# A change to a kernel

A Trainium2 kernel in raw Bass. Each change is traced through the code before it is run; then its result is given, and at the end why.

## The inputs

The reference program's inputs, by name, type and shape:

~~~text
L0_attn_hidden_states: float32 [2, 1024, 256]
L0_attn_Wx: float32 [128, 256]
L0_attn_bx: float32 [128]
L0_attn_Wz: float32 [512, 256]
L0_attn_bz: float32 [512]
L0_attn_conv_w: float32 [512, 1, 4]
L0_attn_conv_b: float32 [512]
L0_attn_WB: float32 [128, 256]
L0_attn_WC: float32 [512, 256]
L0_attn_Wdt_down: float32 [128, 256]
L0_attn_Wdt: float32 [512, 128]
L0_attn_bdt: float32 [512]
L0_attn_A_log: float32 [512, 16]
L0_attn_D: float32 [512]
L0_attn_Wout: float32 [256, 512]
L0_attn_bout: float32 [256]
L0_ffn_gate_kernel: float32 [256, 8]
L0_ffn_w0_kernel: float32 [8, 256, 512]
L0_ffn_w1_kernel: float32 [8, 256, 512]
L0_ffn_wo_kernel: float32 [8, 512, 256]
L0_c: float32 [2, 256]
L0_wmod: float32 [256, 1536]
~~~

## The kernel

This version passes the check below. Parts that the changes do not touch are left out, as marked.

~~~python
import itertools
from contextlib import ExitStack
import numpy as np
import concourse.bass as bass
from concourse import mybir
F32 = mybir.dt.float32
BF16 = mybir.dt.bfloat16
U32 = mybir.dt.uint32
I32 = mybir.dt.int32
ALU = mybir.AluOpType
ACT = mybir.ActivationFunctionType
AX = mybir.AxisListType
P = 128
NB = 2
L = 1024
DM = 256
DIN = 512
DXB = 128
DS = 16
DC = 4
NE = 8
MLP = 512
T = NB * L
NT = T // P
NTB = L // P
KD = DM // P
CH = DIN // P
HF = 512
BLK = P // DS
NG = NB * CH
GS = NG * DS
HC = P // DS
HB = P // (DIN // DXB) // DS
PARTS = 3
KM = MLP // P
LAG = 4
RC = 4
HR = 4
PR = 2
SHARED = (2, 6, 10, 14)
OWN = DS - len(SHARED)
NS = (2 * T - NE) // P + NE
EPS = 1e-5
XW = DM + 5
BX, CB, BDT, DD, BZ, CW, AL = 0, CH, 2 * CH, 3 * CH, 4 * CH, 5 * CH, 5 * CH + CH * DC
NCOL = AL + DIN // BLK
CI8, CIS, CYW, CTRI = P, P + NE, P + NE + NS, P + NE + NS + 2 * P - BLK
SPAIRS = (NS - 3) // 2
RT = T + P
XR = NE * RT + 8 * P
NQ = 4
TQ = NT // NQ
assert NS % 2 and NS - T * 2 // P <= 8
def adaln_mamba_moe(nc, x, cols, rows, consts, sels, cT, wmod, wx, wz, wB, wC, wdd, wdt, wout, gate, w0, w1, wo, out):
    ctx = ExitStack()
    with ctx:
        def sb(name, shape, dt=F32):
            return ctx.enter_context(nc.sbuf_tensor(name, shape, dt))
        def sem(name):
            return ctx.enter_context(nc.semaphore(name))
        xs_dram = nc.dram_tensor("expert_in_scratch", (XR, XW), F32, kind="Internal").ap()
        rows_dram = nc.dram_tensor("mod_rows_scratch", (NB, 4 * DM), F32, kind="Internal").ap()
        B_dram = nc.dram_tensor("B_parts_scratch", (NG, PARTS, 32, L), BF16, kind="Internal").ap()
        A_dram = nc.dram_tensor("A_scratch", (DIN, DS), F32, kind="Internal").ap()
        C_dram = nc.dram_tensor("C_scratch", (NB * DIN, L), F32, kind="Internal").ap()
        du_dram = nc.dram_tensor("du_scratch", (NG, P, L), F32, kind="Internal").ap()
        PS = ctx.enter_context(nc.psum_tensor("PS", [P, 8, HF], F32))
        x_tok = sb("x_tok", [P, NT, DM])
        hT = sb("hT", [P, KD, T])
        uT = sb("uT", [P, NB * CH, L])
# ... lines 71 to 78 left out
        iota_s = sb("iota_s", [P, NS])
# ... lines 80 to 82 left out
        since = sb("since", [P, 1])
# ... lines 84 to 88 left out
        wout_sb = sb("wout_sb", [P, CH, DM])
        wout0 = sb("wout0", [P, CH, DM])
# ... lines 91 to 104 left out
        Y = sb("Y", [P, NB * CH * L])
        POOL = 2 * NE * KD * MLP + NT * XW
        pool = sb("pool", [P, POOL])
        def carve(area, size):
            at = [0]
            def take(n, dt=F32):
                words = n if dt is not BF16 else n // 2
                a = area[:, at[0]:at[0] + words]
                at[0] += words
                assert at[0] <= size, at[0]
                return a if dt is F32 else a.bitcast(dt)
            return take
# ... lines 117 to 161 left out
        h2row = take(NT * XW).rearrange("p (t n) -> p t n", t=NT)
# ... lines 163 to 213 left out
        sel_done, stk_free = sem("sel_done"), sem("stk_free")
        stk_in, crep_in = [sem("stk_in0"), sem("stk_in1")], [sem(f"crep_in{h}") for h in range(RC)]
        brep_mm, exp_done, dbu_done, ud_done = sem("brep_mm"), sem("exp_done"), sem("dbu_done"), sem("ud_done")
        spread_in, shared_done = sem("spread_in"), sem("shared_done")
        scan_done, prod_done, ysum_done, yev_done = sem("scan_done"), sem("prod_done"), sem("ysum_done"), sem("yev_done")
        d_done, zero_rows, xs_zeroed, z_mm, sz_done = (sem(n) for n in ("d_done", "zero_rows", "xs_zeroed", "z_mm", "sz_done"))
        folded, gated, bout_done = (sem(n) for n in ("folded", "gated", "bout_done"))
        regated = sem("regated")
        o_mm, x2_step, stat2_done, aggr2_done, rstd2_done, centred = (
            sem(n) for n in ("o_mm", "x2_step", "stat2_done", "aggr2_done", "rstd2_done", "centred"))
        h2_rows, h2_mm, h2_done, g_mm = (sem(n) for n in ("h2_rows", "h2_mm", "h2_done", "g_mm"))
        route_step, gap_done, ex_done, max_done, index_done, picked, rank_mm, rank_read, count_mm = (
            sem(n) for n in ("route_step", "gap_done", "ex_done", "max_done", "index_done", "picked", "rank_mm", "rank_read", "count_mm"))
        w01_in, wo_in, sent, xg_in = sem("w01_in"), sem("wo_in"), sem("sent"), [sem("xg_in0"), sem("xg_in1")]
        xT_mm, xT_done, h0_mm, h01_mm, sil_done, inter_done = (sem(n) for n in ("xT_mm", "xT_done", "h0_mm", "h01_mm", "sil_done", "inter_done"))
        iT_mm, iT_done, oe_mm, yo_done = (sem(n) for n in ("iT_mm", "iT_done", "oe_mm", "yo_done"))
        x2_out, noted, meta_done, gsel_done, yo_free, added = (sem(n) for n in ("x2_out", "noted", "meta_done", "gsel_done", "yo_free", "added"))
        col_in = sem("col_in")
        ident_by_in, wdt_in, wz_in, placed_w = (sem(n) for n in ("ident_by_in", "wdt_in", "wz_in", "placed_w"))
        placed, tails_known = sem("placed"), sem("tails_known")
        def by_place(rows):
            return rows.rearrange("(h b) n -> b h n", h=HC)
        def owned_to(k):
            return k - shared_to(k)
        def shared_to(k):
            return sum(j < k for j in SHARED)
        def pair(bank):
            return PS[:, bank:bank + 2, :].rearrange("p a n -> p (a n)")
        x_dram = x.rearrange("(t p) n -> p t n", p=P)
        out_dram = out.rearrange("(t p) n -> p t n", p=P)
        block = ctx.enter_context(nc.Block())
        @block.sync
        def _(sp):
            wmod_rows = wmod.rearrange("(k p) n -> p k n", p=P)
            def x_rows(q):
                sp.dma_start(x_tok[:, 4 * q:4 * q + 4, :], x_dram[:, 4 * q:4 * q + 4, :]).then_inc(x_in[q], 16)
            sp.dma_start(wmod_sb[:, :, 0:2 * DM], wmod_rows[:, :, 0:2 * DM]).then_inc(wmod_col_in, 16)
            x_rows(0)
# ... lines 252 to 261 left out
            for c in range(CH):
                sp.dma_start(wout_sb[:, c, :], by_place(wout[P * c:P * c + P, :])).then_inc(w_in, 16)
            sp.wait_ge(acol_turned, 1)
            sp.dma_start(A_dram.rearrange("(n k) s -> n (k s)", k=BLK), aturn).then_inc(acol_out, 16)
# ... lines 266 to 280 left out
            def C_to_dram(b, c):
                sp.wait_ge(C_copied, b * CH + c + 2)
                sp.dma_start(C_dram[b * DIN + c * P:b * DIN + c * P + P, :], C_st[:, c % 2, :]).then_inc(C_out[c % 2], 16)
            def taps_of(c):
                for k in range(DC):
                    sp.dma_start(taps[P // DC * k:P // DC * (k + 1), c % 2, :],
                                 x_pad[P // CH * c:P // CH * (c + 1), k:k + L]).then_inc(taps_in[c % 2], 16)
            def du_to_dram(g):
                sp.wait_ge(du_made, g + 1)
                sp.dma_start(du_dram[g], du_st[g % 2]).then_inc(du_out[g % 2], 16)
# ... lines 291 to 315 left out
            def B_of(g2, r):
                sp.dma_start(stk[0:PARTS * 32, r, :],
                             B_dram[bass.ds(g2 * 2 + r, 1)].rearrange("g a i n -> (g a i) n")).then_inc(stk_in[r], 16)
            def du_of(g2, r):
                sp.dma_start(du[:, r, :], du_dram[bass.ds(g2 * 2 + r, 1)].rearrange("g p n -> (g p) n")).then_inc(du_in[r], 16)
            def w0_of(e):
                sp.wait_ge(exp_done, DS * (e + 1))
                sp.dma_start(w0_sb[:, e], w0[e].rearrange("(k p) n -> p k n", p=P)).then_inc(w01_in, 16)
            def C_of(g2, last):
                for r in range(2):
                    for k in range(DS):
                        sp.wait_ge(prod_done, g2 * (2 * DS) + (r * DS + k + 1))
                        sp.dma_start(crep[:, k % RC, :],
                                     C_dram.rearrange("(h s) n -> h s n", s=DS)[bass.ds((g2 * 2 + r) * HC, HC), k, :]
                                     .unsqueeze(0).broadcast_to([DS, HC, L])).then_inc(crep_in[k % RC], 16)
                        if last and k in (3, 7, 11):
                            w0_of(3 * r + k // 4)
# ... lines 333 to 335 left out
                        if k == DS // 2 + 2 and not (last and r == 1):
                            sp.wait_ge(scan_done, g2 * (2 * DS) + (r * DS + 2))
                            du_of(g2 + r, 1 - r)
            sp.wait_ge(z_mm, 1)
# ... lines 340 to 346 left out
            C_of(NG // 2 - 1, True)
            sp.wait_ge(ysum_done, RC + NG * DS)
            w0_of(NG - 2)
            w0_of(NG - 1)
# ... lines 351 to 355 left out
            for q in range(NQ):
                tiles = slice(TQ * q, TQ * q + TQ)
                sp.wait_ge(x2_step, TQ * q + TQ)
                sp.dma_start(out_dram[:, tiles, :], x_tok[:, tiles, :]).then_inc(x2_out, 16)
            sp.wait_ge(tails_known, 1)
            for e in range(NE):
# ... lines 362 to 364 left out
            sp.wait_ge(xs_zeroed, 16 * (NE + 1))
            sp.wait_ge(sent, 16 * 2 * NT)
            def row_of(slot):
                return sp.value_load(rtab[0:1, bass.ds(slot, 1)], min_val=0, max_val=XR - P)
            def rows_in(first, r):
                sp.dma_start(xg[:, r, :], xs_dram[bass.ds(first, P), :]).then_inc(xg_in[r], 16)
# ... lines 371 to 383 left out
        def _(pe):
# ... lines 385 to 422 left out
                def project(bank, k_chunks, w, rhs, done):
                    for half in range(2):
                        for k in range(k_chunks):
                            m = pe.matmul(PS[:, bank + half, :], w(k), rhs(k, half), start=k == 0, stop=k == k_chunks - 1)
                    m.then_inc(done, 1)
                def h_cols(k, half):
                    return hT[:, k, bass.ds(b * L + half * HF, HF)]
                def x_of():
                    pe.wait_ge(h_done, NB * 4)
                    pe.wait_ge(u_done, b * CH + 2)
                    project(2, KD, lambda k: wx_sb[:, k, :], h_cols, x_mm)
                def conv(c):
                    pe.wait_ge(taps_in[c % 2], b * (64 * CH // 2) + (16 + 64 * (c // 2 + 1)))
                    pe.wait_ge(u_done, b * CH + (c + 1))
                    if c == 1:
                        pe.wait_ge(xpad_done, b + 1)
                    project(2 * (c % 2), 1, lambda k: w_conv[:, c, :],
                            lambda k, half: taps[:, c % 2, HF * half:HF * half + HF], conv_mm)
                def dd_of():
                    pe.wait_ge(dt_free, b * CH + 1)
                    project(4, KD, lambda k: wdd_sb[:, k, :], h_cols, six_mm)
                def B_of():
                    pe.wait_ge(C_copied, b * CH + 1)
                    project(6, KD, lambda k: wB_sb[:, k, :], h_cols, six_mm)
                def dt_of(c):
                    pe.wait_ge(dt_free, b * CH + (c + 1))
                    if c == 0:
                        pe.wait_ge(placed_w, 1)
                    project(4, 1, lambda k: wdt_sb[:, P * c:P * c + P],
                            lambda k, half: dtd[:, HF * half:HF * half + HF], dt_mm)
                def C_of(c):
                    if c == 0:
                        pe.wait_ge(wC_in, 16)
                        pe.wait_ge(six_copied, b * 2 + 2)
                    else:
                        pe.wait_ge(C_copied, b * CH + (c + 1))
                    project(6, KD, lambda k: wC_sb[:, k, P * c:P * c + P], h_cols, C_mm)
# ... lines 460 to 489 left out
            def front(g2, r, k):
                n = g2 * (2 * DS) + (r * DS + k + 1)
                if k == 0:
                    pe.wait_ge(stk_in[r], g2 * 16 + 16)
                if k - 1 in SHARED:
                    pe.wait_ge(spread_in, g2 * (2 * len(SHARED)) + (r * len(SHARED) + shared_to(k)))
                else:
                    pe.wait_ge(dbu_done, g2 * (2 * OWN) + (r * OWN + owned_to(k) + 1))
                for half in range(2):
                    m = pe.matmul(PS[:, 4 + half, :], sel[0:PARTS * 32, k, :], stk[0:PARTS * 32, r, HF * half:HF * half + HF],
                                  start=True, stop=True)
                m.then_inc(brep_mm, 1)
                if k == DS - 1:
                    pe.wait_ge(brep_mm, n)
                    pe.sem_inc(stk_free, 1)
            def back(g2, r, k):
                if k == 0:
                    pe.wait_ge(yev_done, g2 * 2 + (r + 1))
                    pe.wait_ge(ud_done, g2 * 2 + (r + 1))
                    for half in range(2):
                        pe.matmul(PS[:, 6 + half, :], ident[:, :],
                                  uT[:, bass.ds(g2 * 2 + r, 1), HF * half:HF * half + HF].rearrange("p c n -> p (c n)"),
                                  start=True, stop=False)
                pe.wait_ge(prod_done, g2 * (2 * DS) + (r * DS + k + 1 + RC))
                for half in range(2):
                    m = pe.matmul(PS[:, 6 + half, :], ident[:, :], prod[:, k % PR, HF * half:HF * half + HF],
                                  start=False, stop=k == DS - 1)
                m.then_inc(ysum_done, 1)
            def outward_y(t):
                b, at = t // NTB, t % NTB * P
                if t == 0:
                    pe.wait_ge(folded, 2)
                    pe.wait_ge(gated, CH)
                if t in (0, 2):
                    pe.wait_ge(scan_done, 2 + NG * DS - (t == 0))
                if t == NTB:
                    pe.wait_ge(gated, CH * NB)
                if t >= 4:
                    pe.wait_ge(x2_step, t - 3)
                for k in range(CH):
                    m = pe.matmul(PS[:, t % 4, 0:DM], uT[:, b * CH + k, at:at + P], (wout0, wout_sb)[b][:, k, :],
                                  start=k == 0, stop=k == CH - 1)
                m.then_inc(o_mm, 1)
            def blocks_of(g2, last):
                for r in range(2):
                    for k in range(DS):
                        if k + LAG < DS:
                            front(g2, r, k + LAG)
                        elif r == 0 or not last:
                            front(g2 + r, 1 - r, k + LAG - DS)
                        if last and r == 1 and k == DS - 2:
                            outward_y(0)
                            outward_y(1)
                        elif last and r == 1 and k == DS - 1:
                            outward_y(2)
                        back(g2, r, k)
            for k in range(LAG):
                front(0, 0, k)
            with pe.Fori(0, NG // 2 - 1) as g2:
                blocks_of(g2, False)
            blocks_of(NG // 2 - 1, True)
            def turn_h2(t):
                pe.wait_ge(h2_rows, t + 1)
                if t >= 2:
                    pe.wait_ge(h2_done, t - 1)
                for k in range(KD):
                    m = pe.transpose(PS[:, 4 + t % 2, P * k:P * k + P], h2row[:, t, P * k:P * k + P], ident[:, :])
                m.then_inc(h2_mm, 1)
            def logits(t):
                q, i = t // TQ, t % TQ
                pe.wait_ge(h2_done, t + 1)
                if q >= 2 and i == 0:
                    pe.wait_ge(rank_read, q - 1)
                for k in range(KD):
                    m = pe.matmul(PS[:, 6 + q % 2, NE * i:NE * i + NE], h2s[:, t % 2, k, :], gate_sb[:, k, :],
                                  start=k == 0, stop=k == KD - 1)
                m.then_inc(g_mm, 1)
            def ranks(q):
                pe.wait_ge(picked, q + 1)
                for i in range(TQ + (q == NQ - 1)):
                    to = PS[:, 6 + q % 2, P + NE * i:P + NE * i + NE]
                    parts = [(ones, ohs[:, TQ * q + j, :]) for j in range(i)]
                    if q:
                        parts.append((ones, sums[:, q, :]))
                    if i < TQ:
                        parts.append((tri, ohs[:, TQ * q + i, :]))
                    for n, (w, rhs) in enumerate(parts):
                        m = pe.matmul(to, w, rhs, start=n == 0, stop=n == len(parts) - 1)
                m.then_inc(rank_mm, 1)
            for t in range(TQ - 1, 2 * TQ):
                outward_y(t)
            for q in range(NQ):
                first = TQ * q
                turn_h2(first)
                for t in range(first + 1, first + TQ):
                    turn_h2(t)
                    logits(t - 1)
                logits(first + TQ - 1)
                if q < NQ - 2:
                    outward_y(first + 2 * TQ)
                ranks(q)
                if q < NQ - 2:
                    for t in range(first + 2 * TQ + 1, first + 3 * TQ):
                        outward_y(t)
            pe.drain().then_inc(c_over, 1)
            def turn(s2, r):
                pe.wait_ge(xg_in[r], s2 * 16 + 16)
                pe.wait_ge(xT_done, s2 * 2 + (r + 1))
                for k in range(KD):
                    m = pe.transpose(PS[:, 0, P * k:P * k + P], xg[:, r, P * k:P * k + P], ident[:, :])
                m.then_inc(xT_mm, 1)
            def expert_of(s2, r):
                return pe.value_load(etab[0:1, bass.ds(s2 * 2 + r, 1)], min_val=0, max_val=NE - 1)
            def hidden(s2, r):
                e = expert_of(s2, r)
                pe.wait_ge(xT_done, s2 * 2 + (r + 2))
                pe.wait_ge(inter_done, s2 * 2 + (r + 1))
                for bank, w, ready in ((2 + 2 * r, w0_sb, h0_mm), (3 + 2 * r, w1_sb, h01_mm)):
                    for k in range(KD):
                        m = pe.matmul(PS[:, bank, :], xgT[:, r, k, :],
                                      w[:, bass.ds(e, 1), k, :].rearrange("p e n -> p (e n)"), start=k == 0, stop=k == KD - 1)
                    m.then_inc(ready, 1)
            def turn_inter(s2, r):
                pe.wait_ge(inter_done, s2 * 2 + (r + 3))
                pe.wait_ge(iT_done, s2 * 2 + (r + 1))
                for k in range(KM):
                    m = pe.transpose(PS[:, 1, P * k:P * k + P], inter[:, r, P * k:P * k + P], ident[:, :])
                m.then_inc(iT_mm, 1)
            def outward(s2, r):
                e = expert_of(s2, r)
                pe.wait_ge(iT_done, s2 * 2 + (r + 2))
                pe.wait_ge(yo_done, s2 * 2 + (r + 1))
                for k in range(KM):
                    m = pe.matmul(PS[:, 6 + r, 0:DM], intT[:, r, k, :],
                                  wo_sb[:, bass.ds(e, 1), k, :].rearrange("p e n -> p (e n)"), start=k == 0, stop=k == KM - 1)
                m.then_inc(oe_mm, 1)
# ... lines 626 to 651 left out
        def _(act):
# ... lines 653 to 663 left out
            act.dma_start(iota8[:, :], consts[:, CI8:CI8 + NE]).then_inc(small_in, 16)
            act.dma_start(iota_s[:, :], consts[:, CIS:CIS + NS]).then_inc(small_in, 16)
            for c in range(CH):
                act.dma_start(bx_rows[HB * DS * c:HB * DS * c + HB * DS, :],
# ... lines 668 to 672 left out
            def decay_rates():
                act.wait_ge(acol_in, 16 * CH)
                for n in range(NB):
                    act.activation(negA[:, n, :], acol[:, :, :].rearrange("p c s -> p (c s)"), ACT.Exp).then_inc(col_done, 1)
            def place_columns(dst, src):
                act.activation(dst.rearrange("p (t b h) -> p t b h", b=DS, h=HC),
                               src.rearrange("p (t h b) -> p t b h", b=DS, h=HC), ACT.Copy).then_inc(placed_w, 1)
# ... lines 680 to 694 left out
                def padded():
                    act.wait_ge(x_mm, b + 1)
                    for r in range(2):
                        act.wait_ge(taps_in[r], b * (64 * CH // 2) + 16)
                    act.activation(x_pad[:, DC - 1:DC - 1 + L], pair(2), ACT.Identity, bias=bx_rows[:, :]).then_inc(xpad_done, 1)
                def silu_u(c):
                    act.wait_ge(conv_mm, b * CH + (c + 3))
                    act.activation(uT[:, bass.ds(b * CH + c, 1), :], pair(2 * (c % 2)).unsqueeze(1), ACT.Silu,
                                   bias=col[:, CB + c:CB + c + 1]).then_inc(u_done, 1)
                def softplus_in(c):
                    act.wait_ge(dt_mm, b * CH + (c + 1))
                    act.wait_ge(sp_min, b * CH + (c + 1))
                    act.activation(spa[:, c % 2, :], pair(4), ACT.Abs, bias=bdt2[:, c:c + 1]).then_inc(sp_abs, 1)
                    act.activation(delta[:, bass.ds(b * CH + c, 1), :], pair(4).unsqueeze(1),
                                   ACT.Relu, bias=bdt2[:, c:c + 1]).then_inc(dt_free, 1)
                    act.wait_ge(sp_abs, b * CH + (c + 1))
                    act.activation(spa[:, c % 2, :], spa[:, c % 2, :], ACT.Exp, scale=-1.0).then_inc(sp_exp, 1)
                def ln_w(c):
                    act.wait_ge(sp_w, b * CH + (c + 1))
                    act.activation(spl[:, c % 2, :], spw[:, c % 2, :], ACT.Ln).then_inc(sp_ln, 1)
# ... lines 715 to 735 left out
            def spread_rows():
                act.wait_ge(sels_in, 16)
                for j in range(HB):
                    act.activation(sel[0:PARTS * 32].rearrange("p s (b j q) -> p j s b q", j=HB, b=DS)[:, j],
                                   state_rows[0:PARTS * 32, DS * j:DS * j + DS].unsqueeze(2).unsqueeze(3)
                                   .broadcast_to([PARTS * 32, DS, DS, HC // HB]), ACT.Copy).then_inc(sel_done, 1)
# ... lines 742 to 755 left out
            def decays(g2, r, k):
                n = r * DS + k
                act.wait_ge(scan_done, g2 * (2 * DS) + (n + 1))
                act.activation(pair(2 * (k % 2)).unsqueeze(1),
                               delta[:, bass.ds(g2 * 2 + r, 1), :], ACT.Exp,
                               scale=decay[:, bass.ds(g2 * (2 * DS) + n, 1)]).then_inc(exp_done, 1)
            def spread_B(g2, r, k):
                act.wait_ge(brep_mm, g2 * (2 * DS) + (r * DS + k + 1))
                act.activation(spread[:, :], pair(4), ACT.Copy).then_inc(spread_in, 1)
            def leave(g2, r):
                act.wait_ge(ysum_done, g2 * (2 * DS) + ((r + 1) * DS + RC))
                act.sem_inc(passed, 1)
                act.activation(uT[:, bass.ds(g2 * 2 + r, 1), :], pair(6).unsqueeze(1),
                               ACT.Copy).then_inc(yev_done, 1)
            def skip(g2, r):
                chunk = uT[:, bass.ds(g2 * 2 + r, 1), :]
                act.activation(chunk, chunk, ACT.Copy, scale=Dcol[:, bass.ds(g2 * 2 + r, 1)]).then_inc(ud_done, 1)
            def decays_of(g2, first):
                for r in range(2):
                    for k in range(DS):
                        decays(g2, r, k)
                        if k == 1:
                            skip(g2, r)
                        if k + 1 in SHARED:
                            spread_B(g2, r, k + 1)
                        if k == LAG - 1 and not (first and r == 0):
                            leave(g2 - (1 - r), 1 - r)
# ... lines 783 to 786 left out
            def take_h2(t):
                act.wait_ge(h2_mm, t + 1)
                if t >= 2:
                    act.wait_ge(g_mm, t - 1)
                act.activation(h2s[:, t % 2], PS[:, 4 + t % 2, 0:DM].rearrange("p (k n) -> p k n", k=KD), ACT.Copy).then_inc(h2_done, 1)
            def gap_exp(q):
                tiles = slice(TQ * q, TQ * q + TQ)
                act.wait_ge(gap_done, q + 1)
                act.activation(w12[:, 1, tiles], w12[:, 0, tiles], ACT.Exp).then_inc(ex_done, 1)
# ... lines 796 to 800 left out
            def take_rows(s2, r):
                act.wait_ge(xT_mm, s2 * 2 + (r + 1))
                act.wait_ge(h01_mm, s2 * 2 + (r + 1))
                act.activation(xgT[:, r], PS[:, 0, 0:DM].rearrange("p (k n) -> p k n", k=KD),
                               ACT.Copy).then_inc(xT_done, 1)
            def silu_h(s2, r):
                act.wait_ge(h0_mm, s2 * 2 + (r + 1))
                act.wait_ge(inter_done, s2 * 2 + (r + 1))
                act.activation(sil[:, r, :], PS[:, 2 + 2 * r, :], ACT.Silu).then_inc(sil_done, 1)
# ... lines 810 to 822 left out
        def _(dve):
            dve.wait_ge(ident_by_in, 16)
            dve.tensor_reduce(heads, ident_by.rearrange("p (h i s) -> p h s i", h=HB, s=DS), AX.X, ALU.add).then_inc(heads_done, 1)
            def measured_x(q):
                dve.wait_ge(x_in[q], 16)
                for t in range(4 * q, 4 * q + 4):
                    dve.bn_stats(stat[:, t, :], x_tok[:, t, :]).then_inc(stat_done, 1)
            def gathered_x(b):
                for t in range(NTB * b, NTB * b + NTB):
                    dve.wait_ge(stat_done, t + 1)
                    dve.bn_aggr(mv[:, t, :], stat[:, t, :]).then_inc(aggr_done, 1)
            def normal_x(b):
                dve.wait_ge(rstd_done, b * 2 + 2)
                for j in range(2):
                    if b:
                        dve.wait_ge(turned, (b - 1) * 2 + (j + 1))
                    for t in range(4):
                        at = b * NTB + (4 * j + t)
                        dve.tensor_scalar(xn[:, j, t, :], x_tok[:, at, :], mv[:, at, 0:1],
                                          rstd[:, at:at + 1], ALU.subtract, ALU.mult).then_inc(xn_done, 1)
            measured_x(0)
            dve.wait_ge(heads_done, 1)
# ... lines 845 to 876 left out
            dve.wait_ge(small_in, 16 * 3)
            dve.tensor_reduce(since[:, :], tri_f[:, :], AX.X, ALU.add).then_inc(zero_rows, 1)
            dve.wait_ge(zero_rows, 2)
            dve.tensor_scalar(zrow[:, DM:DM + 1], since[:, :], float(1 - P), None, ALU.add).then_inc(zero_rows, 1)
            dve.wait_ge(zero_rows, 3)
            dve.tensor_scalar(since[:, :], since[:, :], float(T + 1 - P), None, ALU.add).then_inc(zero_rows, 1)
            for b in range(NB):
                dve.tensor_copy(Dcol[:, CH * b:CH * b + CH], col[:, DD:DD + CH]).then_inc(d_done, 1)
# ... lines 885 to 891 left out
                def one_plus(c):
                    dve.wait_ge(sp_exp, b * CH + (c + 1))
                    dve.tensor_scalar(spw[:, c % 2, :], spa[:, c % 2, :], 1.0, None, ALU.add).then_inc(sp_w, 1)
                def rounding(c):
                    dve.wait_ge(sp_ln, b * CH + (c + 1))
                    dve.scalar_tensor_tensor(spw[:, c % 2, :], spw[:, c % 2, :], -1.0, spa[:, c % 2, :],
                                             ALU.add, ALU.subtract).then_inc(sp_k, 1)
                def delta_of(c):
                    dve.wait_ge(sp_k, b * CH + (c + 1))
                    dve.tensor_tensor(spl[:, c % 2, :], spl[:, c % 2, :], spw[:, c % 2, :], ALU.subtract).then_inc(sp_sub, 1)
                    dve.wait_ge(sp_sub, b * CH + (c + 1))
                    dve.tensor_tensor(spl[:, c % 2, :], spl[:, c % 2, :], spa[:, c % 2, :], ALU.min).then_inc(sp_min, 1)
                    dve.wait_ge(sp_min, b * CH + (c + 3))
                    dve.wait_ge(dt_free, b * CH + (c + 2))
                    chunk = delta[:, bass.ds(b * CH + c, 1), :]
                    dve.tensor_tensor(chunk, spl[:, c % 2:c % 2 + 1, :], chunk, ALU.add).then_inc(delta_done, 1)
                def copy_C(c):
                    dve.wait_ge(C_mm, b * CH + (c + 1))
                    dve.wait_ge(C_out[c % 2], b * 32 + 16 * (c // 2 + 1))
                    dve.tensor_copy(C_st[:, c % 2, :], pair(6)).then_inc(C_copied, 1)
# ... lines 912 to 936 left out
            ga = [grow[:, b, 0, :].unsqueeze(1) for b in range(NB)]
            dve.tensor_tensor(wout0[:, :, :], wout_sb[:, :, :], ga[0].broadcast_to([P, CH, DM]), ALU.mult).then_inc(folded, 1)
            dve.wait_ge(folded, 1)
            dve.tensor_tensor(wout_sb[:, :, :], wout_sb[:, :, :], ga[1].broadcast_to([P, CH, DM]), ALU.mult).then_inc(folded, 1)
            dve.wait_ge(folded, 2)
            for b in range(NB):
                mine = x_tok[:, NTB * b:NTB * b + NTB, :]
                dve.tensor_tensor(grow[:, b, 0, :], grow[:, b, 0, :], row, ALU.mult).then_inc(bout_done, 1)
                dve.wait_ge(bout_done, 2 * b + 1)
                dve.tensor_tensor(mine, mine, ga[b].broadcast_to([P, NTB, DM]), ALU.add).then_inc(bout_done, 1)
            def drive(g2, r, k):
                n = r * DS + k
                if k == 0:
                    dve.wait_ge(du_in[r], g2 * 16 + 16)
                dve.wait_ge(brep_mm, g2 * (2 * DS) + (n + 1))
                dve.wait_ge(scan_done, g2 * (2 * DS) + (n + 1))
                dve.tensor_tensor(dbu[:, owned_to(k) % 2, :], pair(4), du[:, r, :], ALU.mult).then_inc(dbu_done, 1)
            def scan(g2, r, k):
                n = r * DS + k
                dve.wait_ge(exp_done, g2 * (2 * DS) + (n + 1))
                if k in SHARED:
                    driven = spread[:, :]
                    dve.wait_ge(shared_done, g2 * (2 * len(SHARED)) + (r * len(SHARED) + shared_to(k) + 1))
                else:
                    driven = dbu[:, owned_to(k) % 2, :]
                    dve.wait_ge(dbu_done, g2 * (2 * OWN) + (r * OWN + owned_to(k) + 2))
                dve.wait_ge(prod_done, g2 * (2 * DS) + (n + RC - HR + 1))
                dve.tensor_tensor_scan(hst[:, k % HR, :], pair(2 * (k % 2)), driven, 0.0,
                                       ALU.mult, ALU.add).then_inc(scan_done, 1)
            def driven_of(g2, last):
                for r in range(2):
                    for k in range(1, DS):
                        if k not in SHARED:
                            drive(g2, r, k)
                        scan(g2, r, k - 1)
                    if r == 0 or not last:
                        drive(g2 + r, 1 - r, 0)
                    scan(g2, r, DS - 1)
            drive(0, 0, 0)
            with dve.Fori(0, NG // 2 - 1) as g2:
                driven_of(g2, False)
            driven_of(NG // 2 - 1, True)
            route = [0]
            def step(ins):
                ins.then_inc(route_step, 1)
                route[0] += 1
            def settled():
                dve.wait_ge(route_step, route[0])
            def route_tables():
                dve.wait_ge(ysum_done, RC + NG * DS)
                step(dve.tensor_copy(tri, tri_f[:, :]))
                step(dve.memset(ones, 1.0))
                step(dve.memset(onef, 1.0))
                step(dve.tensor_scalar(e_rows, iota8[:, :], float(RT), None, ALU.mult))
            def added_y(t):
                dve.wait_ge(o_mm, t + 1)
                dve.tensor_tensor(x_tok[:, t, :], PS[:, t % 4, 0:DM], x_tok[:, t, :], ALU.add).then_inc(x2_step, 1)
            def measured(t):
                dve.wait_ge(x2_step, t + 1)
                dve.bn_stats(stat[:, t, :], x_tok[:, t, :]).then_inc(stat2_done, 1)
            def gathered(t):
                dve.wait_ge(stat2_done, t + 1)
                dve.bn_aggr(mv[:, t, :], stat[:, t, :]).then_inc(aggr2_done, 1)
            def centre(t):
                if t >= TQ:
                    dve.wait_ge(h2_rows, t - TQ + 1)
                dve.wait_ge(aggr2_done, t + 1)
                dve.scalar_tensor_tensor(x2n[:, t % TQ, :], x_tok[:, t, :], mv[:, t, 0:1], grow[:, t // NTB, 2, :],
                                         ALU.subtract, ALU.mult).then_inc(centred, 1)
            def h2_of(t):
                dve.wait_ge(centred, t + 1)
                dve.wait_ge(rstd2_done, 2 * (t // TQ) + 2)
                dve.scalar_tensor_tensor(h2row[:, t, 0:DM], x2n[:, t % TQ, :], rstd[:, t:t + 1], grow[:, t // NTB, 3, :],
                                         ALU.mult, ALU.add).then_inc(h2_rows, 1)
            def pick(q):
# ... lines 1012 to 1037 left out
            def weights(q):
                tiles = slice(TQ * q, TQ * q + TQ)
                dve.wait_ge(ex_done, q + 1)
                step(dve.tensor_scalar(w12[:, 2, tiles], w12[:, 1, tiles], 1.0, None, ALU.add))
                step(dve.tensor_copy(h2row[:, tiles, DM + 2], idx2[:, q, 0, :]))
                settled()
                step(dve.reciprocal(w12[:, 2, tiles], w12[:, 2, tiles]))
                settled()
                step(dve.tensor_tensor(h2row[:, tiles, DM + 4], w12[:, 1, tiles], w12[:, 2, tiles], ALU.mult))
                settled()
                step(dve.tensor_tensor(h2row[:, tiles, DM + 3], w12[:, 2, tiles], h2row[:, tiles, DM + 4], ALU.subtract))
            def place_of(q):
                tiles = slice(TQ * q, TQ * q + TQ)
# ... lines 1051 to 1062 left out
            def gate_y(c):
                dve.wait_ge(yev_done, 1 + c + 1)
                dve.tensor_tensor(uT[:, c, :], uT[:, c, :], szT[:, c, :], ALU.mult).then_inc(gated, 1)
            def residual(q):
                first = TQ * q
                added_y(first)
                for t in range(first + 1, first + TQ):
                    added_y(t)
                    measured(t - 1)
                measured(first + TQ - 1)
                for t in range(first, first + TQ):
                    gathered(t)
            def normal_h2(q):
                for t in range(TQ * q, TQ * q + TQ):
                    centre(t)
                for t in range(TQ * q, TQ * q + TQ):
                    h2_of(t)
            residual(0)
            gate_y(NG - 1)
            normal_h2(0)
            route_tables()
            for q in range(NQ):
                if q < NQ - 1:
                    residual(q + 1)
                pick(q)
                weights(q)
                place_of(q)
                if q < NQ - 1:
                    normal_h2(q + 1)
            step(dve.tensor_copy(cnt, PS[:, 6 + (NQ - 1) % 2, P + TQ * NE:P + TQ * NE + NE]))
            settled()
            dve.tensor_tensor(tail_row[:, :], cnt, e_rows, ALU.add).then_inc(tails_known, 1)
            step(dve.tensor_scalar(cnti, cnt, float(P - 1), None, ALU.add))
            dve.wait_ge(tails_known, 1)
            settled()
            step(dve.tensor_scalar(cnti, cnti, 7, None, ALU.arith_shift_right))
# ... lines 1099 to 1101 left out
            step(dve.tensor_tensor_scan(off, onef, cnt, 0.0, ALU.mult, ALU.add))
            step(dve.tensor_scalar(fall, cnt, float(-P), float(RT), ALU.mult, ALU.add))
            settled()
            step(dve.tensor_tensor(reach, iota_s[:, :].unsqueeze(1).broadcast_to([P, NE, NS]),
                                   off.unsqueeze(2).broadcast_to([P, NE, NS]), ALU.is_ge))
            settled()
            step(dve.tensor_reduce(ef[:, :], reach.rearrange("p j s -> p s j"), AX.X, ALU.add))
            settled()
            step(dve.tensor_scalar(etab[:, :], ef[:, :], float(NE - 1), None, ALU.min))
            step(dve.tensor_tensor(reach, reach, fall.unsqueeze(2).broadcast_to([P, NE, NS]), ALU.mult))
            settled()
            step(dve.tensor_reduce(rf, reach.rearrange("p j s -> p s j"), AX.X, ALU.add))
            settled()
            step(dve.scalar_tensor_tensor(rf, iota_s[:, :], float(P), rf, ALU.mult, ALU.add))
            settled()
            step(dve.tensor_copy(rtab[:, :], rf))
            dve.drain().then_inc(c_over, 1)
            def gate_h(s2, r):
                dve.wait_ge(sil_done, s2 * 2 + (r + 1))
                dve.wait_ge(h01_mm, s2 * 2 + (r + 3))
                dve.wait_ge(iT_mm, s2 * 2 + (r + 1))
                dve.tensor_tensor(inter[:, r, :], sil[:, r, :], PS[:, 3 + 2 * r, :], ALU.mult).then_inc(inter_done, 1)
            def take_inter(s2, r):
                dve.wait_ge(iT_mm, s2 * 2 + (r + 3))
                dve.wait_ge(oe_mm, s2 * 2 + (r + 1))
                dve.tensor_copy(intT[:, r].rearrange("p k n -> p (k n)"), PS[:, 1, :]).then_inc(iT_done, 1)
            def noted_of(s2, r):
                slot = bass.ds(s2 * 2 + r, 1)
                dve.wait_ge(xg_in[r], s2 * 16 + 16)
                dve.tensor_scalar(wsel[:, slot], xg[:, r, DM + 2:DM + 3], ef[:, slot], xg[:, r, DM + 3:DM + 4],
                                  ALU.is_equal, ALU.mult).then_inc(meta_done, 1)
                dve.tensor_copy(btab[:, slot], xg[:, r, DM + 1:DM + 2]).then_inc(meta_done, 1)
                dve.tensor_scalar(ptab[:, slot], xg[:, r, DM:DM + 1], -1.0, float(T), ALU.mult, ALU.add).then_inc(meta_done, 1)
                dve.wait_ge(meta_done, s2 * 8 + (4 * r + 1))
                dve.tensor_tensor(wtab[:, slot], wsel[:, slot], xg[:, r, DM + 4:DM + 5], ALU.add).then_inc(meta_done, 1)
            def leave(s2, r):
                slot = bass.ds(s2 * 2 + r, 1)
                dve.wait_ge(meta_done, s2 * 8 + 4 * (r + 1))
                dve.wait_ge(yo_done, s2 * 2 + (r + 1))
                dve.scalar_tensor_tensor(gsel[:, r, :], grow[:, 1, 1, :], btab[:, slot], grow[:, 0, 1, :],
                                         ALU.mult, ALU.add).then_inc(gsel_done, 1)
                dve.wait_ge(gsel_done, s2 * 2 + (r + 1))
                dve.wait_ge(oe_mm, s2 * 2 + (r + 3))
                dve.wait_ge(yo_free, s2 * 2 + (r + 1))
                dve.scalar_tensor_tensor(yo[:, r, :], PS[:, 6 + r, 0:DM], wtab[:, slot], gsel[:, r, :],
                                         ALU.mult, ALU.mult).then_inc(yo_done, 1)
# ... lines 1148 to 1171 left out
        def _(gp):
            gp.memset(nhalf[:, :], -0.5).then_inc(nhalf_done, 1)
            gp.wait_ge(nhalf_done, 1)
            for b in range(NB):
                half = slice(NTB * b, NTB * b + NTB)
                gp.wait_ge(aggr_done, NTB * b + NTB)
                gp.tensor_scalar(rstd[:, half], mv[:, half, 1], EPS, None, ALU.add).then_inc(rstd_done, 1)
                gp.wait_ge(rstd_done, 2 * b + 1)
                gp.tensor_tensor(rstd[:, half], rstd[:, half], nhalf[:, half], ALU.pow).then_inc(rstd_done, 1)
            for g in range(NG):
# ... lines 1182 to 1185 left out
                if g >= 2:
                    gp.wait_ge(du_out[g % 2], 16 * (g // 2))
                gp.tensor_tensor(du_st[g % 2], delta[:, g, :], uT[:, g, :], ALU.mult).then_inc(du_made, 1)
            def weigh(g2, r, k):
                n = r * DS + k
                gp.wait_ge(scan_done, g2 * (2 * DS) + (n + 3))
                gp.wait_ge(crep_in[k % RC], g2 * (2 * DS // RC * 16) + (n // RC + 1) * 16)
                gp.wait_ge(ysum_done, g2 * (2 * DS) + (n + RC - PR + 1))
                gp.tensor_tensor(prod[:, k % PR, :], hst[:, k % HR, :], crep[:, k % RC, :], ALU.mult).then_inc(prod_done, 1)
            def gate_y(g2, r):
                chunk = bass.ds(g2 * 2 + r, 1)
                gp.wait_ge(yev_done, g2 * 2 + (r + 2))
                gp.sem_inc(passed, 1)
                gp.tensor_tensor(uT[:, chunk, :], uT[:, chunk, :], szT[:, chunk, :], ALU.mult).then_inc(gated, 1)
            def weighed_of(g2, first):
                for r in range(2):
                    for k in range(DS):
                        if k + 2 in SHARED:
                            share(g2, r, k + 2)
                        weigh(g2, r, k)
                        if k == RC + 2 and not (first and r == 0):
                            gate_y(g2 - (1 - r), 1 - r)
            def share(g2, r, k):
                gp.wait_ge(du_in[r], g2 * 16 + 16)
                gp.wait_ge(spread_in, g2 * (2 * len(SHARED)) + (r * len(SHARED) + shared_to(k) + 1))
                gp.tensor_tensor(spread[:, :], spread[:, :], du[:, r, :], ALU.mult).then_inc(shared_done, 1)
            gp.sem_inc(ysum_done, RC)
            weighed_of(0, True)
            with gp.Fori(1, NG // 2) as g2:
                weighed_of(g2, False)
            gp.wait_ge(ysum_done, RC + NG * DS)
            gp.memset(h2row[:, 0:NTB, DM + 1], 0.0)
            gp.memset(h2row[:, NTB:NT, DM + 1], 1.0).then_inc(noted, 1)
            gp.tensor_scalar(h2row[:, :, DM], iota_s[:, 0:NT], float(-P), since[:, :], ALU.mult, ALU.add).then_inc(noted, 1)
            def rstd_of(q):
                tiles = slice(TQ * q, TQ * q + TQ)
                gp.wait_ge(aggr2_done, TQ * q + TQ)
                gp.tensor_scalar(rstd[:, tiles], mv[:, tiles, 1], EPS, None, ALU.add).then_inc(rstd2_done, 1)
                gp.wait_ge(rstd2_done, 2 * q + 1)
                gp.tensor_tensor(rstd[:, tiles], rstd[:, tiles], nhalf[:, tiles], ALU.pow).then_inc(rstd2_done, 1)
            def send(q, part):
                for t, i in list(itertools.product(range(TQ * q, TQ * q + TQ), range(2)))[part]:
                    gp.indirect_dma_start(out=xs_dram, out_offset=bass.IndirectOffsetOnAxis(ap=posu[:, i, t:t + 1], axis=0),
                                          in_=h2row[:, t, :], in_offset=None).then_inc(sent, 16)
            rstd_of(0)
            rstd_of(1)
            gp.wait_ge(noted, 2)
            for q in range(NQ):
                gp.wait_ge(placed, q + 1)
                if q < NQ - 2:
                    send(q, slice(0, 3))
                    rstd_of(q + 2)
                    send(q, slice(3, 2 * TQ))
                else:
                    send(q, slice(0, 2 * TQ))
            gp.wait_ge(x2_out, 16 * 4)
            gp.sem_inc(yo_free, 2)
            for slot in range(NS):
                gp.wait_ge(yo_done, 2 + slot + 1)
                if slot:
                    gp.wait_ge(added, 16 * slot)
# ... lines 1247 to 1251 left out
def kernel(**inputs):
# ... lines 1253 to 1256 left out
    a = {k[3:]: _np.asarray(v) for k, v in inputs.items()}
    at = {k.replace("attn_", ""): v for k, v in a.items()}
    def by_channel(v):
        v = v.reshape(CH, P, -1)
        return v.transpose(1, 0, 2).reshape(P, -1)
    def repeated(v):
        v = v.reshape(DXB // DS, 1, DS, -1)
        return _np.broadcast_to(v, (DXB // DS, DIN // DXB, DS, v.shape[-1])).reshape(DIN, -1)
    cols = _np.concatenate([by_channel(repeated(at["bx"])), by_channel(at["conv_b"]), by_channel(at["bdt"]),
                            by_channel(at["D"]), by_channel(at["bz"]), by_channel(at["conv_w"].reshape(DIN, DC)),
# ... lines 1267 to 1287 left out
    for name, v in arrays.items():
        v = _np.ascontiguousarray(v)
        feeds[f"in_{name}"] = v
        args.append(nc.dram_tensor(f"in_{name}", v.shape, _mybir.dt.from_np(v.dtype), kind="ExternalInput").ap())
    args.append(nc.dram_tensor("out", (T, DM), _mybir.dt.float32, kind="ExternalOutput").ap())
# ... lines 1293 to 1296 left out
~~~

## The check

Each version is built for the chip and then run in the instruction-level simulator with its race detector on. The run must end, and the outputs must be finite and agree with the reference within bounds. A version can fail by a data race, a semaphore race, a deadlock, NaN or inf, wrong values, a read of memory that it has not written, or a refusal by the build. The simulator fills memory that was never written with NaN and refuses most reads of bytes that still belong to an earlier tile. The race detector takes semaphore waits and drains, with what follows from them, as order. Queue order serves between TensorE's matmuls and transposes, except in the row-tile case below; on another engine it does not order a compute instruction's write after an earlier compute instruction's read, whatever the distance. It also counts as data races, when nothing orders them, two engines on one PSUM bank and 32-partition quadrant, reads included; two matmuls from different row tiles of one tiling mode into one bank and quadrant; and two Pool instructions in which different Q7 cores both read or both write the same 16 partitions, the cores being counted from each operand's start partition. A wait on an engine's compute instruction covers its earlier compute instructions. Most reads of SBUF or PSUM bytes last written under another tensor's name are refused, padding included.

## Change 1, to the kernel above

~~~diff
--- before.py
+++ after.py
@@ -231,6 +231,8 @@
         col_in = sem("col_in")
         ident_by_in, wdt_in, wz_in, placed_w = (sem(n) for n in ("ident_by_in", "wdt_in", "wz_in", "placed_w"))
         placed, tails_known = sem("placed"), sem("tails_known")
+        def o_bank(t):
+            return (4, 5)[t] if t < 2 else (t - 2) % 4
         def by_place(rows):
             return rows.rearrange("(h b) n -> b h n", h=HC)
         def owned_to(k):
@@ -520,14 +522,16 @@
                 if t == 0:
                     pe.wait_ge(folded, 2)
                     pe.wait_ge(gated, CH)
-                if t in (0, 2):
-                    pe.wait_ge(scan_done, 2 + NG * DS - (t == 0))
+                    pe.wait_ge(dbu_done, 1 + NG * OWN)
+                    pe.wait_ge(spread_in, NG * len(SHARED))
+                if t in (2, 4):
+                    pe.wait_ge(scan_done, 2 + NG * DS - (t == 2))
                 if t == NTB:
                     pe.wait_ge(gated, CH * NB)
-                if t >= 4:
+                if t >= 6:
                     pe.wait_ge(x2_step, t - 3)
                 for k in range(CH):
-                    m = pe.matmul(PS[:, t % 4, 0:DM], uT[:, b * CH + k, at:at + P], (wout0, wout_sb)[b][:, k, :],
+                    m = pe.matmul(PS[:, o_bank(t), 0:DM], uT[:, b * CH + k, at:at + P], (wout0, wout_sb)[b][:, k, :],
                                   start=k == 0, stop=k == CH - 1)
                 m.then_inc(o_mm, 1)
             def blocks_of(g2, last):
@@ -537,12 +541,13 @@
                             front(g2, r, k + LAG)
                         elif r == 0 or not last:
                             front(g2 + r, 1 - r, k + LAG - DS)
-                        if last and r == 1 and k == DS - 2:
+                        ending = last and r == 1 and k >= DS - 3
+                        if ending and k == DS - 3:
                             outward_y(0)
                             outward_y(1)
-                        elif last and r == 1 and k == DS - 1:
-                            outward_y(2)
                         back(g2, r, k)
+                        if ending:
+                            outward_y(k - DS + 5)
             for k in range(LAG):
                 front(0, 0, k)
             with pe.Fori(0, NG // 2 - 1) as g2:
@@ -576,7 +581,7 @@
                     for n, (w, rhs) in enumerate(parts):
                         m = pe.matmul(to, w, rhs, start=n == 0, stop=n == len(parts) - 1)
                 m.then_inc(rank_mm, 1)
-            for t in range(TQ - 1, 2 * TQ):
+            for t in range(5, 2 * TQ):
                 outward_y(t)
             for q in range(NQ):
                 first = TQ * q
@@ -983,14 +988,14 @@
             def settled():
                 dve.wait_ge(route_step, route[0])
             def route_tables():
-                dve.wait_ge(ysum_done, RC + NG * DS)
+                dve.wait_ge(prod_done, RC + NG * DS)
                 step(dve.tensor_copy(tri, tri_f[:, :]))
                 step(dve.memset(ones, 1.0))
                 step(dve.memset(onef, 1.0))
                 step(dve.tensor_scalar(e_rows, iota8[:, :], float(RT), None, ALU.mult))
             def added_y(t):
                 dve.wait_ge(o_mm, t + 1)
-                dve.tensor_tensor(x_tok[:, t, :], PS[:, t % 4, 0:DM], x_tok[:, t, :], ALU.add).then_inc(x2_step, 1)
+                dve.tensor_tensor(x_tok[:, t, :], PS[:, o_bank(t), 0:DM], x_tok[:, t, :], ALU.add).then_inc(x2_step, 1)
             def measured(t):
                 dve.wait_ge(x2_step, t + 1)
                 dve.bn_stats(stat[:, t, :], x_tok[:, t, :]).then_inc(stat2_done, 1)
@@ -1075,12 +1080,14 @@
             def normal_h2(q):
                 for t in range(TQ * q, TQ * q + TQ):
                     centre(t)
+                if q == 0:
+                    dve.wait_ge(ysum_done, RC + NG * DS)
                 for t in range(TQ * q, TQ * q + TQ):
                     h2_of(t)
             residual(0)
+            route_tables()
+            normal_h2(0)
             gate_y(NG - 1)
-            normal_h2(0)
-            route_tables()
             for q in range(NQ):
                 if q < NQ - 1:
                     residual(q + 1)
@@ -1213,10 +1220,6 @@
             weighed_of(0, True)
             with gp.Fori(1, NG // 2) as g2:
                 weighed_of(g2, False)
-            gp.wait_ge(ysum_done, RC + NG * DS)
-            gp.memset(h2row[:, 0:NTB, DM + 1], 0.0)
-            gp.memset(h2row[:, NTB:NT, DM + 1], 1.0).then_inc(noted, 1)
-            gp.tensor_scalar(h2row[:, :, DM], iota_s[:, 0:NT], float(-P), since[:, :], ALU.mult, ALU.add).then_inc(noted, 1)
             def rstd_of(q):
                 tiles = slice(TQ * q, TQ * q + TQ)
                 gp.wait_ge(aggr2_done, TQ * q + TQ)
@@ -1228,6 +1231,10 @@
                     gp.indirect_dma_start(out=xs_dram, out_offset=bass.IndirectOffsetOnAxis(ap=posu[:, i, t:t + 1], axis=0),
                                           in_=h2row[:, t, :], in_offset=None).then_inc(sent, 16)
             rstd_of(0)
+            gp.wait_ge(ysum_done, RC + NG * DS)
+            gp.memset(h2row[:, 0:NTB, DM + 1], 0.0)
+            gp.memset(h2row[:, NTB:NT, DM + 1], 1.0).then_inc(noted, 1)
+            gp.tensor_scalar(h2row[:, :, DM], iota_s[:, 0:NT], float(-P), since[:, :], ALU.mult, ALU.add).then_inc(noted, 1)
             rstd_of(1)
             gp.wait_ge(noted, 2)
             for q in range(NQ):
~~~

### Trace

1. The diff by hunk.
   - `o_bank(t)`: tiles 0 and 1 map to banks 4 and 5; tiles 2, 3, 4, 5, 6 map to banks 0, 1, 2, 3, 0, and so on.
   - `outward_y`: tile 0 waits on `dbu_done` and `spread_in`; the `scan_done` waits move to tiles 2 and 4; the `x2_step` wait starts at tile 6.
   - `blocks_of`: tiles 0 and 1 go before `back(13)`; tiles 2, 3, 4 follow `back(13)`, `back(14)`, `back(15)` of the last chunk. The later loop starts at 5.
   - `route_tables` waits on `prod_done`; `added_y` reads `o_bank(t)`.
   - `normal_h2(0)` gets the `ysum_done` wait between the centre and `h2_of` loops. The order becomes residual, tables, normal_h2, gate_y.
   - Pool: `rstd_of(0)` moves ahead of the `ysum_done` wait and the `h2row` column writes.

2. Tile count. The last half gives t = 0 and 1 at k = 13, then `k - DS + 5` = 2, 3, 4. `range(5, 8)` gives 5, 6, 7. The q loop starts at 8 as before. Each tile is issued once and in order, so `o_mm >= t + 1` still names tile t.

3. Are banks 4 and 5 free at tile 0? The last `front` (k = 15) is issued at k = 11, earlier on the same TensorE. The readers are `drive` on VectorE and `spread_B` on ScalarE. `front` k waits for `owned_to(k) + 1`, and `scan` waits for `owned_to(k) + 2` after its own drive, so `dbu_done` starts at 1. With NG = 8 and OWN = 12, the value 97 means all 96 drives have completed, k = 15 included. `spread_in` is awaited at `shared_to(k) + 1` after its own copy, so it starts at 0; 32 means all 32 copies. Both reader sets are closed by these two waits.

4. Banks 0 to 3. `decays` writes banks 0-1 for even k and 2-3 for odd k, and `scan` reads them. `decays` n waits `scan_done >= n + 1` for the scan two back, so the start is 2. Tile 2 waits 2 + 128 - 1 = 129: scan 14 is finished, and banks 0 and 1 have no later user in the loop. Tile 3 (bank 1) follows in the queue. Tile 4 waits 130: scan 15 is done, so 2 and 3 are free for tiles 4 and 5. The Trainium skill's PSUM page says that two engines on one bank and quadrant collide, reads included; these waits keep them apart.

5. Bank reuse. Tile 6 uses bank 0, last held by tile 2, and waits `x2_step >= 3`, which is tile 2 added. Tile 7 waits 4 (tile 3, bank 1); tile 15 waits 12 (tile 11; both map to bank 1). `turn_h2(0)` writes bank 4 after `h2_rows >= 1`, and `h2_of(0)` follows through `centred` the additions of tiles 0 and 1. Bank 5 is covered likewise.

6. Could tile 0's early waits close a cycle? Tile 0 needs drive 15, which needs brep 15 (issued) and scan 13. Scan 13 needs exp 13 and product 9; product 9 waits for sum 7, already issued. Spread 14 needs brep 14 and earlier scans. None needs `back(13)`. Tile 2 needs scan 14, hence product 10 and the shared drive. Pool reaches share 14 before weigh 12, after weigh 11, which needs sum 9. Tile 4 needs scan 15, hence product 11. No cycle appears.

7. Does the new order on VectorE and Pool block? `residual(0)` needs `o_mm >= 4`: tile 3 follows `back(14)`, needing product 14. Pool issues all products before `rstd_of(0)`, which then needs `aggr2_done >= 4`. VectorE waits for products, centres, waits for sums (`back(15)` does not wait for tile additions), then uses `rstd2_done >= 2`. `gate_y(7)` waits for ScalarE's leave. TensorE can wait on tile 8 until `gated >= 8`; before it stand only tiles up to 7 and the q = 0 transposes and logits, which need `h2_rows` 1 to 4. VectorE supplies those before the gate. `residual(1)` needs tiles 4 to 7, issued earlier. This closes.

8. Does `gated >= 4` stay unambiguous? Pool gates chunks 0 to 6; VectorE's increment comes after `o_mm`, hence after TensorE's wait for 4. The wait for 8 needs every increment.

9. Is `h2row` written over live loop data? Pool still waits `ysum_done >= 132` (RC = 4 plus 128) before its columns, and `h2_of` has the same wait in front for q = 0. Later q follow in VectorE program order behind that wait. The Pool columns and VectorE's `0:DM` are disjoint, and `noted` is still awaited before `send`.

10. What may `tri`, `ones`, `onef` and `e_rows` overlap? Their carving is left out. `prod_done >= 132` covers every reader of `crep`, `hst`, `spread`, `du`, `dbu` and the decay chain. It does not cover TensorE's reads of `prod[:, 1, :]` in `back(15)`. `prod` itself would be the dangerous neighbour; no printed line puts it there. `x2n` in `centre` is likewise written before the sums end; its place is left out too.

11. Does anything overlap `szT` chunk 7, now read after `h2_of`? In the kernel above, `centre(0)` followed `gate_y` with no wait covering that read, and Pool's `h2row` columns ran unordered beside it. An overlap with either would already race, so neither overlaps. The tables and `h2s` are not settled by this argument, since waits stood between them and the gate; their places are left out.

12. Same-engine values. `added_y` reads `x_tok` from the `bout_done` addition: TensorE's tile 0 waits on all drives, later VectorE instructions, so `o_mm` carries that order. `rstd_of(0)` reads `mv` behind `aggr2_done`. ScalarE's leave reads banks 6 and 7, and `logits` writes bank 6 after `h2_done`. The last leave's place is in left-out ScalarE lines; a leave ahead of `take_h2` is covered.

13. Weighing. The riskiest new access in print is the matmul of tile 0 into bank 4, closed by `pe.wait_ge(dbu_done, 1 + NG * OWN)` with `spread_in`. The remaining doubt is a hidden overlap of the tables, `x2n` or `h2s`, which would be a data race. No printed line shows one; the forecast is a pass.

Verdict before the run: it passes the check (chance of passing: 78 in 100).

### Result

The version passed the check. It also gave the right result on a Trainium2 chip.

## Why change 1 passed

A near version failed with a data race:

~~~text
PsumBankConflict: PSUM bank conflict (core 0): DVE READ(PS) and the earlier PE WRITE(PS) both use PSUM bank 0, partitions 0-31, and nothing orders them: the earlier instruction is PE instruction #705 and engine DVE is only synchronized with PE instructions through #695.
Prior Instruction I-1690 :  PE Matmult out=[dt.float32@PS_set:[[4096, 128], [1, 256]]] in=[dt.float32@wout0_set+768:[[1024, 128], [1, 256]], dt.float32@uT_set+3328:[[8192, 128], [1, 128]]] start_tensor_calc=False stop_tensor_calc=True tile_size=(128, 128) tile_position=(0, 0)  update:S[o_mm]++1
[cut]
~~~

From that version to this one:

~~~diff
--- before.py
+++ after.py
@@ -996,5 +996,5 @@
             def added_y(t):
                 dve.wait_ge(o_mm, t + 1)
-                dve.tensor_tensor(x_tok[:, t, :], PS[:, t % 4, 0:DM], x_tok[:, t, :], ALU.add).then_inc(x2_step, 1)
+                dve.tensor_tensor(x_tok[:, t, :], PS[:, o_bank(t), 0:DM], x_tok[:, t, :], ALU.add).then_inc(x2_step, 1)
             def measured(t):
                 dve.wait_ge(x2_step, t + 1)
~~~

The easiest place to break is the agreement between writer and reader over the new banks. `outward_y` now writes `PS[:, o_bank(t), 0:DM]`. Tile 0 is therefore in bank 4, tile 1 in bank 5 and tile 2 in bank 0. `dve.wait_ge(o_mm, t + 1)` covers TensorE's work up to tile t and no later tile, so VectorE must read tile t's own bank. The line `PS[:, o_bank(t), 0:DM]` in `added_y` ensures that.

The near version read `PS[:, t % 4, 0:DM]`. Its message names a PE write to bank 0 with `uT_set+3328` and `wout0_set+768`: chunk 3, token offset 256, which is the last matmul of tile 2. VectorE was ordered only through PE #695, ten before #705. That fits tile 0's last matmul, followed by four of tile 1, two of `back` and four of tile 2. The reader is thus likely `added_y(0)`. The rule is the check's and the PSUM page's: two engines on one bank and quadrant need an order, reads included.

The other new uses hold too. `dbu_done` at 97 and `spread_in` at 32 end the readers of banks 4 and 5; `scan_done` at 129 and 130 ends those of banks 0-1 and 2-3. From tile 6, `x2_step >= t - 3` names the tile that last held the bank.

The trace in hindsight. The forecast was right. Steps 3 to 5 decided it: 97, 32, 129 and 130 recount correctly, and tiles 6, 7 and 15 reuse the banks of tiles 2, 3 and 11. The reader's side, where the near version broke, was only recorded in step 1 and never tested as a risk. Step 10 rests on left-out carving. It names `back(15)`; `back(14)` is also beyond `prod_done >= 132`, but `o_mm >= 4` in `residual(0)` covers it. Step 11 argues about `h2row` from its Pool columns alone, and step 12 leaves the last `leave` to left-out lines. The simulator pass settles these doubts for the race check; the separate chip run gave the right result but does not prove each order.

To carry over. When a change remaps which PSUM bank a tile index uses, check that every writer and reader of that index uses the same map, then recompute each reuse wait from the tile that last held the bank.
